# A change to a kernel

A Trainium2 kernel in Tile for eight cores. Each change is traced through the code before it is run; then its result is given, and at the end why.

## The inputs

From the reference program:

~~~python
kernel_name = 'mk_decoder_postln_d1_seqx_r4_303fdc'
~~~

The reference program's inputs, by name, type and shape, before any split over the cores:

~~~text
x: bfloat16 [32, 256, 256]
ctx_1024: bfloat16 [32, 256, 256]
L0_attn_Wq: bfloat16 [256, 256]
L0_attn_Wf: bfloat16 [256, 256]
L0_attn_Wi: bfloat16 [256, 256]
L0_attn_g_weight: bfloat16 [256]
L0_attn_Wo: bfloat16 [256, 256]
L0_xattn_w_kv: bfloat16 [256, 2048]
L0_xattn_w_q: bfloat16 [256, 1024]
L0_xattn_w_out1: bfloat16 [1024, 256]
L0_xattn_w_out2: bfloat16 [256, 256]
L0_xattn_gamma: bfloat16 [256]
L0_ffn_gate_w: bfloat16 [256, 8]
L0_ffn_gate_b: bfloat16 [8]
L0_ffn_w1: bfloat16 [8, 256, 512]
L0_ffn_b1: bfloat16 [8, 512]
L0_ffn_w2: bfloat16 [8, 512, 256]
L0_ffn_b2: bfloat16 [8, 256]
~~~

## The kernel

This version passes the check below. Lines that stand in the diff are not repeated here, as marked.

~~~python
# ... lines 1 to 3 stand in the diff
F32 = mybir.dt.float32
U16 = mybir.dt.uint16
A = mybir.ActivationFunctionType
OP = mybir.AluOpType
# ... lines 8 to 103 stand in the diff
            V.tensor_copy(dst, pt[:])
# ... lines 105 to 188 stand in the diff
                Kv = K[:].rearrange("p f (n two h) -> p f n two h", two=2, h=h)
                Av = Ah.rearrange("p f (n two) -> p f n two", two=2)
# ... lines 191 to 266 stand in the diff
            ms = sm.tile([128, 4], F32, name="ms", tag="ms")
# ... lines 268 to 276 stand in the diff
                        T.matmul(p[:, i2], oT[:, hf, i * 128:(i + 1) * 128], wo1g[:, hf], start=hf == 0, stop=hf == 1)
# ... lines 278 to 335 stand in the diff
                        T.matmul(p[:, i2], r1[:, k, i * 128:(i + 1) * 128], wu2[:, k], start=k == 0, stop=k == 1)
                for i2 in range(2):
                    i = j * 2 + i2
                    st = sm.tile([128, 6], F32, name="st2", tag="stx")
# ... lines 340 to 354 stand in the diff
            lg = sm.tile([128, 4, 8], F32, name="lg", tag="lg")
            lt = sm.tile([128, 4, 8], F32, name="lt", tag="lt")
            t8 = sm.tile([128, 4, 8], F32, name="t8", tag="t8")
            ex = sm.tile([128, 4, 8], F32, name="ex", tag="ex")
            mk = sm.tile([128, 4, 8], F32, name="mk", tag="mk")
            sd = sm.tile([128, 4], F32, name="sd", tag="sd")
            w = sm.tile([128, 4, 8], F32, name="w", tag="w")
            wb = sm.tile([128, 4, 8], BF, name="wb", tag="wb")
            V.tensor_tensor(lg[:], pl[:], gtb[:].unsqueeze(1).to_broadcast([128, 4, 8]), OP.add)
            V.tensor_tensor(lt[:], lg[:], tie[:].unsqueeze(1).to_broadcast([128, 4, 8]), OP.add)
            for i in range(4):
                V.max(t8[:, i], lt[:, i])
            V.tensor_tensor(ex[:], lg[:], t8[:, :, 0:1].to_broadcast([128, 4, 8]), OP.subtract)
            S.activation(ex[:], ex[:], A.Exp)
            V.tensor_reduce(sd[:], ex[:], X, OP.add)
            V.reciprocal(sd[:], sd[:])
            V.tensor_tensor(mk[:], lt[:], t8[:, :, 1:2].to_broadcast([128, 4, 8]), OP.is_ge)
# ... lines 372 to 405 stand in the diff
                            T.matmul(p[:, i2], hT[:, k, i * 128:(i + 1) * 128], w2[:, e, k], start=k == 0, stop=k == 3)
# ... lines 407 to 427 stand in the diff
~~~

## The check

Each version is built for the chip and then run in the instruction-level simulator with its race detector on. The run must end, and the outputs must be finite and agree with the reference within bounds. A version can fail by a data race, a semaphore race, a deadlock, NaN or inf, wrong values, a read of memory that it has not written, or a refusal by the build. The simulator fills memory that was never written with NaN and refuses most reads of bytes that still belong to an earlier tile. Tile gives a tile its slot at its first write; tiles of one tag take their slots in the order in which the code first writes them, while other ready work may be reordered; a deadlock over slots is found when the kernel is built. The race detector takes semaphore waits and drains, with what follows from them, as order. Queue order serves between TensorE's matmuls and transposes, except in the row-tile case below; on another engine it does not order a compute instruction's write after an earlier compute instruction's read, whatever the distance. It also counts as data races, when nothing orders them, two engines on one PSUM bank and 32-partition quadrant, reads included; two matmuls from different row tiles of one tiling mode into one bank and quadrant; and two Pool instructions in which different Q7 cores both read or both write the same 16 partitions, the cores being counted from each operand's start partition. A wait on an engine's compute instruction covers its earlier compute instructions. Most reads of SBUF or PSUM bytes last written under another tensor's name are refused, padding included.

## Change 1, to the kernel above

~~~diff
--- before.py
+++ after.py
@@ -1,3 +1,4 @@
+import contextlib
 import numpy as np
 from concourse import mybir
 BF = mybir.dt.bfloat16
@@ -8,96 +9,113 @@
 X = mybir.AxisListType.X
 C_Q = 0.5 * 32 ** -0.5
 LN_EPS = 1e-5
-LEVELS = (1, 2, 4, 8, 16)
 def input_shard_spec():
     s = (("core_a", "core_b", "hbm"), None, None)
     return {"x": s, "ctx_1024": s}
 def level_masks():
     s = np.arange(32)[:, None]
     t = np.arange(32)[None, :]
-    ms = [s == t]
-    for h in LEVELS:
-        ms.append((s // (2 * h) == t // (2 * h)) & ((s // h) % 2 == 0) & ((t // h) % 2 == 1))
-    m = np.stack(ms, axis=1).astype(np.uint16)
-    return np.tile(m, (4, 1, 1))
+    def lev(h):
+        return (s // (2 * h) == t // (2 * h)) & ((s // h) % 2 == 0) & ((t // h) % 2 == 1)
+    ms = [s == t, lev(1), lev(2), lev(4) | lev(8) | lev(16)]
+    return np.tile(np.stack(ms, axis=1).astype(np.uint16), (4, 1, 1))
 def kernel(tc, ins, outs):
     nc = tc.nc
     V, S, G, T = nc.vector, nc.scalar, nc.gpsimd, nc.tensor
     out = outs[0]
-    import contextlib
     with contextlib.ExitStack() as es:
         cst = es.enter_context(tc.sbuf_pool(name="cst", bufs=1))
         wk = es.enter_context(tc.sbuf_pool(name="wk", bufs=2))
         sm = es.enter_context(tc.sbuf_pool(name="sm", bufs=4))
-        mst = contextlib.ExitStack()
-        mid = mst.enter_context(tc.sbuf_pool(name="mid", bufs=1))
-        psA = es.enter_context(tc.psum_pool(name="psA", bufs=4))
-        psS = es.enter_context(tc.psum_pool(name="psS", bufs=2))
-        def bank(shape, dt=F32):
-            return psA.tile(shape, dt, name="pA", tag="pA")
-        def bank2(shape, dt=F32):
-            return psS.tile(shape, dt, name="pS", tag="pS")
+        ps = es.enter_context(tc.psum_pool(name="ps", bufs=1))
+        glst = contextlib.ExitStack()
+        gl = glst.enter_context(tc.sbuf_pool(name="gl", bufs=1))
+        NB = {"g": 4, "s": 2, "o": 2}
+        def bank(tag, shape, dt=F32):
+            return ps.tile(shape, dt, name="p" + tag, tag="p" + tag, bufs=NB[tag])
+        def merge(*streams):
+            live = [[0.0, i, g] for i, g in enumerate(streams)]
+            while live:
+                live.sort(key=lambda u: (u[0], u[1]))
+                try:
+                    live[0][0] = next(live[0][2])
+                except StopIteration:
+                    live.pop(0)
         xt = cst.tile([128, 8, 256], BF, name="xt", tag="xt")
         ct = cst.tile([128, 8, 256], BF, name="ct", tag="ct")
-        nc.sync.dma_start(out=xt[:], in_=ins["x"].rearrange("b (i p) d -> p (b i) d", p=128))
         wq1 = cst.tile([128, 2, 256], BF, name="wq1")
         wf1 = cst.tile([128, 2, 256], BF, name="wf1")
         wi1 = cst.tile([128, 2, 256], BF, name="wi1")
         wo1 = cst.tile([128, 2, 256], BF, name="wo1")
-        for t, n in ((wq1, "L0_attn_Wq"), (wf1, "L0_attn_Wf"), (wi1, "L0_attn_Wi"), (wo1, "L0_attn_Wo")):
-            nc.scalar.dma_start(out=t[:], in_=ins[n].rearrange("(k p) n -> p k n", p=128))
-        ident = cst.tile([128, 128], BF, name="ident")
-        idt = nc.inline_tensor(np.eye(128, dtype=np.float32), name="identf")
-        nc.gpsimd.dma_start(out=ident[:], in_=idt[:])
-        mask = cst.tile([128, 6, 32], U16, name="mask")
-        mt = nc.inline_tensor(level_masks().reshape(128, 192), name="lmask")
-        nc.gpsimd.dma_start(out=mask[:].rearrange("p a b -> p (a b)"), in_=mt[:])
-        nc.sync.dma_start(out=ct[:], in_=ins["ctx_1024"].rearrange("b (i p) d -> p (b i) d", p=128))
-        wkv = mid.tile([128, 2, 2048], BF, name="wkv")
-        nc.sync.dma_start(out=wkv[:], in_=ins["L0_xattn_w_kv"].rearrange("(k p) n -> p k n", p=128))
-        gw = cst.tile([128, 2], BF, name="gw")
-        nc.gpsimd.dma_start(out=gw[:], in_=ins["L0_attn_g_weight"].rearrange("(k p) -> p k", p=128))
-        wq2 = mid.tile([128, 2, 1024], BF, name="wq2")
-        nc.sync.dma_start(out=wq2[:], in_=ins["L0_xattn_w_q"].rearrange("(k p) n -> p k n", p=128))
-        wu1 = mid.tile([128, 8, 256], BF, name="wu1")
-        nc.sync.dma_start(out=wu1[:], in_=ins["L0_xattn_w_out1"].rearrange("(k p) n -> p k n", p=128))
-        wu2 = mid.tile([128, 2, 256], BF, name="wu2")
-        nc.sync.dma_start(out=wu2[:], in_=ins["L0_xattn_w_out2"].rearrange("(k p) n -> p k n", p=128))
-        gam = cst.tile([128, 256], BF, name="gam")
-        nc.gpsimd.dma_start(out=gam[:], in_=ins["L0_xattn_gamma"][:].partition_broadcast(128))
-        gtw = cst.tile([128, 2, 8], BF, name="gtw")
-        nc.gpsimd.dma_start(out=gtw[:], in_=ins["L0_ffn_gate_w"].rearrange("(k p) n -> p k n", p=128))
-        gtb = cst.tile([128, 8], BF, name="gtb")
-        nc.gpsimd.dma_start(out=gtb[:], in_=ins["L0_ffn_gate_b"][:].partition_broadcast(128))
-        b1r = cst.tile([32, 128], BF, name="b1r")
-        nc.gpsimd.dma_start(out=b1r[:], in_=ins["L0_ffn_b1"].rearrange("e (m p) -> (e m) p", p=128))
-        b2r = cst.tile([8, 256], BF, name="b2r")
-        nc.gpsimd.dma_start(out=b2r[:], in_=ins["L0_ffn_b2"][:, :])
+        wkv = gl.tile([128, 2, 2048], BF, name="wkv")
+        wq2 = cst.tile([128, 2, 1024], BF, name="wq2")
+        wu1 = cst.tile([128, 8, 256], BF, name="wu1")
+        wu2 = cst.tile([128, 2, 256], BF, name="wu2")
         w1 = cst.tile([128, 8, 2, 512], BF, name="w1")
         w2 = cst.tile([128, 8, 4, 256], BF, name="w2")
+        gw = cst.tile([128, 2], BF, name="gw")
+        gam = cst.tile([128, 256], BF, name="gam")
+        gtw = cst.tile([128, 2, 8], BF, name="gtw")
+        gtb = cst.tile([128, 8], BF, name="gtb")
+        b1r = cst.tile([32, 128], BF, name="b1r")
+        b2r = cst.tile([8, 256], BF, name="b2r")
+        mask = cst.tile([128, 4, 32], U16, name="mask")
+        mt = nc.inline_tensor(level_masks().reshape(128, 128), name="lmask")
+        def wload(eng, t, n):
+            eng.dma_start(out=t[:], in_=ins[n].rearrange("(k p) n -> p k n", p=128))
+        xs = ins["x"].rearrange("b (i p) d -> p (b i) d", p=128)
+        nc.sync.dma_start(out=xt[:, 0:4], in_=xs[:, 0:4])
+        wload(nc.scalar, wf1, "L0_attn_Wf")
+        wload(nc.scalar, wq1, "L0_attn_Wq")
+        wload(nc.sync, wi1, "L0_attn_Wi")
+        nc.sync.dma_start(out=mask[:].rearrange("p a b -> p (a b)"), in_=mt[:])
+        cs = ins["ctx_1024"].rearrange("b (i p) d -> p (b i) d", p=128)
+        nc.sync.dma_start(out=ct[:, 0:4], in_=cs[:, 0:4])
+        wload(nc.sync, wkv, "L0_xattn_w_kv")
+        nc.sync.dma_start(out=ct[:, 4:8], in_=cs[:, 4:8])
+        wload(nc.sync, wo1, "L0_attn_Wo")
+        nc.sync.dma_start(out=gw[:], in_=ins["L0_attn_g_weight"].rearrange("(k p) -> p k", p=128))
+        nc.sync.dma_start(out=xt[:, 4:8], in_=xs[:, 4:8])
+        wload(nc.sync, wq2, "L0_xattn_w_q")
+        wload(nc.sync, wu1, "L0_xattn_w_out1")
+        wload(nc.sync, wu2, "L0_xattn_w_out2")
+        nc.sync.dma_start(out=gam[:], in_=ins["L0_xattn_gamma"][:].partition_broadcast(128))
+        wload(nc.sync, gtw, "L0_ffn_gate_w")
+        nc.sync.dma_start(out=gtb[:], in_=ins["L0_ffn_gate_b"][:].partition_broadcast(128))
+        nc.sync.dma_start(out=b1r[:], in_=ins["L0_ffn_b1"].rearrange("e (m p) -> (e m) p", p=128))
+        nc.sync.dma_start(out=b2r[:], in_=ins["L0_ffn_b2"][:, :])
         for e in range(8):
             nc.sync.dma_start(out=w1[:, e], in_=ins["L0_ffn_w1"][e].rearrange("(k p) n -> p k n", p=128))
             nc.sync.dma_start(out=w2[:, e], in_=ins["L0_ffn_w2"][e].rearrange("(k p) n -> p k n", p=128))
+        ident = cst.tile([128, 128], BF, name="ident")
+        G.memset(ident[:], 0.0)
+        G.affine_select(out=ident[:], in_=ident[:], compare_op=OP.not_equal, fill=1.0, base=0, pattern=[[-1, 128]], channel_multiplier=1)
         ones = cst.tile([128, 1], BF, name="ones")
-        V.memset(ones[:], 1.0)
+        G.memset(ones[:], 1.0)
         mhalf = cst.tile([128, 8], F32, name="mhalf")
         G.memset(mhalf[:], -0.5)
         tie = cst.tile([128, 8], F32, name="tie")
         for e in range(8):
             G.memset(tie[:, e:e + 1], -e * 2.0 ** -22)
+        V2 = [cst.tile([128, 4, 16, 65], BF, name=f"V2{g}") for g in range(2)]
+        for g in range(2):
+            G.memset(V2[g][:, :, :, 64:65], 1.0)
+        kT = [cst.tile([128, 8, 512], BF, name=f"kT{g}") for g in range(2)]
+        ATf = gl.tile([128, 4, 8, 128], BF, name="ATf")
         gwf = cst.tile([128, 2], F32, name="gwf")
-        V.tensor_copy(gwf[:], gw[:])
         wo1g = cst.tile([128, 2, 256], BF, name="wo1g")
-        for k in range(2):
-            V.tensor_scalar(wo1g[:, k], wo1[:, k], gwf[:, k:k + 1], None, OP.mult)
-        pb = bank([128, 32], BF)
-        T.transpose(pb[:], b1r[:], ident[0:32, 0:32])
         b1c = cst.tile([128, 32], F32, name="b1c")
-        V.tensor_copy(b1c[:], pb[:])
+        def late_consts():
+            V.tensor_copy(gwf[:], gw[:])
+            for k in range(2):
+                V.tensor_scalar(wo1g[:, k], wo1[:, k], gwf[:, k:k + 1], None, OP.mult)
+            pb = bank("o", [128, 32], BF)
+            T.transpose(pb[:], b1r[:], ident[0:32, 0:32])
+            V.tensor_copy(b1c[:], pb[:])
         def rstd_of(dst, src, n):
             G.tensor_tensor(dst, src, mhalf[:, 0:n], OP.pow)
-        def transposed(src, dst, tt0, ntt):
-            pt = bank([128, 2, ntt * 128], BF)
+        def transposed(tag, src, dst, tt0, ntt, eng=None):
+            pt = bank(tag, [128, 2, ntt * 128], BF)
             for cb in range(2):
                 for i in range(ntt):
                     T.transpose(pt[:, cb, i * 128:(i + 1) * 128], src[:, tt0 + i, cb * 128:(cb + 1) * 128], ident[:])
@@ -105,84 +123,87 @@
         x1 = cst.tile([128, 8, 256], BF, name="x1")
         x2 = cst.tile([128, 8, 256], BF, name="x2", tag="xt")
         mine = cst.tile([128, 8, 256], BF, name="mine", tag="ct")
-        ATf = [mid.tile([128, 4, 8, 128], BF, name=f"ATf{g}") for g in range(2)]
-        for g in range(2):
-            G.memset(ATf[g][:], 0.0)
-        V2 = [mid.tile([128, 4, 16, 65], BF, name=f"V2{g}") for g in range(2)]
-        for g in range(2):
-            G.memset(V2[g][:, :, :, 64:65], 1.0)
-        kT = [mid.tile([128, 8, 512], BF, name=f"kT{g}") for g in range(2)]
-        def layernorm_to(dst, y, g, tag):
-            mv = sm.tile([128, 4, 2], F32, name="mv", tag="mv" + tag)
-            for i in range(4):
+        def layernorm_to(dst, y, tag, n=4):
+            mv = sm.tile([128, n, 2], F32, name="mv", tag="mv" + tag)
+            for i in range(n):
                 st = sm.tile([128, 6], F32, name="st", tag="st" + tag)
-                V.bn_stats(st[:], y[:, i])
+                V.bn_stats(st[:], y(i))
                 V.bn_aggr(mv[:, i], st[:])
-            ve = sm.tile([128, 4], F32, name="ve", tag="ve" + tag)
+            ve = sm.tile([128, n], F32, name="ve", tag="ve" + tag)
             V.tensor_scalar(ve[:], mv[:, :, 1], LN_EPS, None, OP.add)
-            rs = sm.tile([128, 4], F32, name="rs", tag="rs" + tag)
-            rstd_of(rs[:], ve[:], 4)
-            for i in range(4):
-                V.tensor_scalar(dst(i), y[:, i], mv[:, i, 0:1], rs[:, i:i + 1], OP.subtract, OP.mult)
+            rs = sm.tile([128, n], F32, name="rs", tag="rs" + tag)
+            rstd_of(rs[:], ve[:], n)
+            for i in range(n):
+                V.tensor_scalar(dst(i), y(i), mv[:, i, 0:1], rs[:, i:i + 1], OP.subtract, OP.mult)
         def kv_proj(g):
             cT = wk.tile([128, 2, 512], BF, name="cT", tag="xT", bufs=3)
-            transposed(ct, cT[:], g * 4, 4)
+            transposed("o", ct, cT[:], g * 4, 4)
             for hp in range(8):
-                p = bank([128, 512])
+                p = bank("s", [128, 512])
                 for k in range(2):
                     T.matmul(p[:], wkv[:, k, hp * 128:(hp + 1) * 128], cT[:, k], start=k == 0, stop=k == 1)
                 S.copy(kT[g][:, hp], p[:])
+                yield (hp + 1) / 16
             for tt in range(4):
                 for n in range(2):
-                    p = bank([128, 8, 64])
+                    p = bank("s", [128, 8, 64])
                     for k in range(2):
                         T.matmul(p[:].rearrange("p a b -> p (a b)"), cT[:, k, tt * 128:(tt + 1) * 128],
                                  wkv[:, k, 1024 + n * 512:1024 + (n + 1) * 512], start=k == 0, stop=k == 1)
                     S.copy(V2[g][:, tt, n * 8:(n + 1) * 8, 0:64], p[:])
+                    yield (9 + tt * 2 + n) / 16
         def gla(g):
+            N = 22
             xT = wk.tile([128, 2, 512], BF, name="xT", tag="xT", bufs=3)
-            transposed(xt, xT[:], g * 4, 4)
-            Q = wk.tile([128, 2, 512], BF, name="Q", tag="Q")
-            K = wk.tile([128, 2, 512], BF, name="K", tag="K")
-            a = wk.tile([128, 2, 512], F32, name="a", tag="a", bufs=1)
-            v = wk.tile([128, 4, 256], BF, name="v", tag="v")
+            transposed("o", xt, xT[:], g * 4, 4)
+            Q = gl.tile([128, 2, 512], BF, name="Q", tag="Q", bufs=2)
+            K = gl.tile([128, 2, 512], BF, name="K", tag="K", bufs=2)
+            a = gl.tile([128, 2, 512], F32, name="a", tag="a")
+            v = gl.tile([128, 4, 256], BF, name="v", tag="v", bufs=2)
             for hf in range(2):
-                p = bank([128, 512])
+                p = bank("g", [128, 512])
                 for k in range(2):
                     T.matmul(p[:], wf1[:, k, hf * 128:(hf + 1) * 128], xT[:, k], start=k == 0, stop=k == 1)
-                th = wk.tile([128, 512], F32, name="th", tag="th", bufs=2)
+                th = gl.tile([128, 512], F32, name="th", tag="th", bufs=2)
                 S.activation(th[:], p[:], A.Tanh, scale=0.5)
                 G.tensor_scalar(a[:, hf], th[:], 0.5, 0.5, OP.mult, OP.add)
                 V.tensor_scalar(K[:, hf], th[:], -0.5, 0.5, OP.mult, OP.add)
-                p = bank([128, 512])
+                p = bank("g", [128, 512])
                 for k in range(2):
                     T.matmul(p[:], wq1[:, k, hf * 128:(hf + 1) * 128], xT[:, k], start=k == 0, stop=k == 1)
-                tq = wk.tile([128, 512], F32, name="tq", tag="th", bufs=2)
+                tq = gl.tile([128, 512], F32, name="tq", tag="th", bufs=2)
                 S.activation(tq[:], p[:], A.Tanh, scale=0.5)
                 V.scalar_tensor_tensor(Q[:, hf], tq[:], 1.0, p[:], OP.add, OP.mult)
+                yield (1 + hf) / N
             for t2 in range(2):
-                p = bank([128, 2, 256])
+                p = bank("o", [128, 2, 256])
                 for j in range(2):
                     tt = t2 * 2 + j
                     for k in range(2):
                         T.matmul(p[:, j], xT[:, k, tt * 128:(tt + 1) * 128], wi1[:, k], start=k == 0, stop=k == 1)
                 S.copy(v[:, t2 * 2:t2 * 2 + 2], p[:])
-            AT32 = wk.tile([128, 4, 8, 32], BF, name="AT32", tag="AT32")
+            yield 3 / N
+            AT32 = gl.tile([128, 4, 8, 32], BF, name="AT32", tag="AT32", bufs=2)
             G.memset(AT32[:], 0.0)
+            if g == 0:
+                G.memset(ATf[:], 0.0)
             def idx(b, hf, i):
                 return (b * 2 + hf) * 2 + i
-            def small_level(li):
-                for hd in range(4):
-                    r = slice(hd * 32, hd * 32 + 32)
-                    p = bank([128, 8, 32])
-                    for b in range(2):
-                        for hf in range(2):
-                            for i in range(2):
-                                for c in range(4):
-                                    t0 = b * 256 + i * 128 + c * 32
-                                    T.matmul(p[c * 32:c * 32 + 32, idx(b, hf, i)], K[r, hf, t0:t0 + 32], Q[r, hf, t0:t0 + 32],
-                                             start=True, stop=True, tile_position=(hd * 32, c * 32))
-                    V.copy_predicated(AT32[:, hd], mask[:, li].unsqueeze(1).to_broadcast([128, 8, 32]), p[:])
+            BHI = [(b, hf, i) for b in range(2) for hf in range(2) for i in range(2)]
+            def pairs(p, hd, h):
+                r = slice(hd * 32, hd * 32 + 32)
+                for b, hf, i in BHI:
+                    for c in range(4):
+                        t0 = b * 256 + i * 128 + c * 32
+                        if h <= 4:
+                            blocks = [(32, 0, 32)]
+                        else:
+                            blocks = [(j * 2 * h + h, j * 2 * h + h, j * 2 * h + 2 * h) for j in range(32 // (2 * h))]
+                        for m, ta, tb in blocks:
+                            T.matmul(p[c * 32:c * 32 + m, idx(b, hf, i), ta:tb], K[r, hf, t0:t0 + m], Q[r, hf, t0 + ta:t0 + tb],
+                                     start=True, stop=True, tile_position=(hd * 32, c * 32))
+            def put(p, hd, li):
+                V.copy_predicated(AT32[:, hd], mask[:, li].unsqueeze(1).to_broadcast([128, 8, 32]), p[:])
             def update(h, Ah):
                 n = 512 // (2 * h)
                 Qv = Q[:].rearrange("p f (n two h) -> p f n two h", two=2, h=h)
@@ -191,76 +212,97 @@
                 for hf in range(2):
                     V.tensor_tensor(Qv[:, hf, :, 1], Qv[:, hf, :, 1], Av[:, hf, :, 0].unsqueeze(2).to_broadcast([128, n, h]), OP.mult)
                     G.tensor_tensor(Kv[:, hf, :, 0], Kv[:, hf, :, 0], Av[:, hf, :, 1].unsqueeze(2).to_broadcast([128, n, h]), OP.mult)
-                A2 = wk.tile([128, 2, n], F32, name="A2", tag=f"A{h}", bufs=1)
+                if h == 64:
+                    return None
+                A2 = gl.tile([128, 2, n], F32, name="A2", tag=f"A{h}")
                 G.tensor_tensor(A2[:], Av[:, :, :, 0], Av[:, :, :, 1], OP.mult)
                 return A2[:]
-            small_level(0)
+            def plain(h, li):
+                for hd in range(4):
+                    p = bank("g", [128, 8, 32])
+                    pairs(p, hd, h)
+                    put(p, hd, li)
+            plain(0, 0)
+            yield 4 / N
             V.tensor_tensor(Q[:], Q[:], a[:], OP.mult)
-            Ah = a[:]
-            for li, h in enumerate(LEVELS):
-                small_level(li + 1)
-                Ah = update(h, Ah)
+            yield 5 / N
+            plain(1, 1)
+            yield 6 / N
+            Ah = update(1, a[:])
+            yield 7 / N
+            plain(2, 2)
+            yield 8 / N
+            Ah = update(2, Ah)
+            yield 9 / N
+            pg = [bank("g", [128, 8, 32]) for _ in range(4)]
+            for hd in range(4):
+                pairs(pg[hd], hd, 4)
+            Ah = update(4, Ah)
+            yield 10 / N
+            for hd in range(4):
+                pairs(pg[hd], hd, 8)
+            Ah = update(8, Ah)
+            yield 11 / N
+            for hd in range(4):
+                pairs(pg[hd], hd, 16)
+                put(pg[hd], hd, 3)
+            Ah = update(16, Ah)
+            yield 12 / N
             for c in range(4):
                 r = slice(c * 32, c * 32 + 32)
-                V.tensor_copy(ATf[g][r, :, :, c * 32:c * 32 + 32], AT32[r])
+                V.tensor_copy(ATf[r, :, :, c * 32:c * 32 + 32], AT32[r])
+            yield 13 / N
             for hd in range(4):
                 r = slice(hd * 32, hd * 32 + 32)
-                p = bank([128, 8, 32])
-                for b in range(2):
-                    for hf in range(2):
-                        for i in range(2):
-                            for c in (0, 2):
-                                t0 = b * 256 + i * 128 + c * 32
-                                T.matmul(p[c * 32:c * 32 + 32, idx(b, hf, i)], K[r, hf, t0:t0 + 32], Q[r, hf, t0 + 32:t0 + 64],
-                                         start=True, stop=True, tile_position=(hd * 32, c * 32))
+                p = bank("g", [128, 8, 32])
+                for b, hf, i in BHI:
+                    for c in (0, 2):
+                        t0 = b * 256 + i * 128 + c * 32
+                        T.matmul(p[c * 32:c * 32 + 32, idx(b, hf, i)], K[r, hf, t0:t0 + 32], Q[r, hf, t0 + 32:t0 + 64],
+                                 start=True, stop=True, tile_position=(hd * 32, c * 32))
                 for c in (0, 2):
                     r = slice(c * 32, c * 32 + 32)
-                    S.copy(ATf[g][r, hd, :, (c + 1) * 32:(c + 2) * 32], p[r])
+                    S.copy(ATf[r, hd, :, (c + 1) * 32:(c + 2) * 32], p[r])
             Ah = update(32, Ah)
+            yield 14 / N
             for hd in range(4):
                 r = slice(hd * 32, hd * 32 + 32)
-                p = bank([64, 8, 64])
-                for b in range(2):
-                    for hf in range(2):
-                        for i in range(2):
-                            t0 = b * 256 + i * 128
-                            T.matmul(p[:, idx(b, hf, i)], K[r, hf, t0:t0 + 64], Q[r, hf, t0 + 64:t0 + 128],
-                                     start=True, stop=True, tile_position=(hd * 32, 0))
-                S.copy(ATf[g][0:64, hd, :, 64:128], p[:])
-            Ah = update(64, Ah)
-            AT128 = wk.tile([128, 4, 4, 128], BF, name="AT128", tag="AT128", bufs=1)
+                p = bank("g", [64, 8, 64])
+                for b, hf, i in BHI:
+                    t0 = b * 256 + i * 128
+                    T.matmul(p[:, idx(b, hf, i)], K[r, hf, t0:t0 + 64], Q[r, hf, t0 + 64:t0 + 128],
+                             start=True, stop=True, tile_position=(hd * 32, 0))
+                S.copy(ATf[0:64, hd, :, 64:128], p[:])
+            update(64, Ah)
+            yield 15 / N
+            AT128 = gl.tile([128, 4, 4, 128], BF, name="AT128", tag="AT128")
             for hd in range(4):
                 r = slice(hd * 32, hd * 32 + 32)
-                p = bank([128, 4, 128])
+                p = bank("g", [128, 4, 128])
                 for b in range(2):
                     for hf in range(2):
                         t0 = b * 256
                         T.matmul(p[:, b * 2 + hf], K[r, hf, t0:t0 + 128], Q[r, hf, t0 + 128:t0 + 256],
                                  start=True, stop=True, tile_position=(hd * 32, 0))
                 S.copy(AT128[:, hd], p[:])
-            oT = wk.tile([128, 2, 512], BF, name="oT", tag="oT", bufs=1)
-            oq = wk.tile([128, 2, 512], BF, name="oq", tag="oq", bufs=1)
+            yield 16 / N
+            oT = gl.tile([128, 2, 512], BF, name="oT", tag="oT")
+            oq = gl.tile([128, 2, 512], BF, name="oq", tag="oq")
             for hf in range(2):
-                p = bank([128, 2, 256])
-                for b in range(2):
+                p = bank("g", [128, 2, 256])
+                def av(b, lo, hi, vt, rhs, start, stop):
                     for hd in range(4):
                         c0 = hf * 128 + hd * 32
-                        r = slice(hd * 32, hd * 32 + 32)
-                        T.matmul(p[r, b, 0:128], v[:, b * 2, c0:c0 + 32], ATf[g][:, hd, idx(b, hf, 0)], start=True, stop=True,
+                        T.matmul(p[hd * 32:hd * 32 + 32, b, lo:hi], v[:, vt, c0:c0 + 32], rhs(hd), start=start, stop=stop,
                                  tile_position=(0, hd * 32))
-                    for hd in range(4):
-                        c0 = hf * 128 + hd * 32
-                        r = slice(hd * 32, hd * 32 + 32)
-                        T.matmul(p[r, b, 128:256], v[:, b * 2 + 1, c0:c0 + 32], ATf[g][:, hd, idx(b, hf, 1)], start=True, stop=False,
-                                 tile_position=(0, hd * 32))
-                    for hd in range(4):
-                        c0 = hf * 128 + hd * 32
-                        r = slice(hd * 32, hd * 32 + 32)
-                        T.matmul(p[r, b, 128:256], v[:, b * 2, c0:c0 + 32], AT128[:, hd, b * 2 + hf], start=False, stop=True,
-                                 tile_position=(0, hd * 32))
+                for b in range(2):
+                    av(b, 0, 128, b * 2, lambda hd: ATf[:, hd, idx(b, hf, 0)], True, True)
+                    av(b, 128, 256, b * 2 + 1, lambda hd: ATf[:, hd, idx(b, hf, 1)], True, False)
+                    av(b, 128, 256, b * 2, lambda hd: AT128[:, hd, b * 2 + hf], False, True)
                 S.activation(oq[:, hf], p[:].rearrange("p a b -> p (a b)"), A.Square)
-                S.copy(oT[:, hf], p[:].rearrange("p a b -> p (a b)"))
-            pss = bank([128, 4])
+                V.tensor_copy(oT[:, hf], p[:].rearrange("p a b -> p (a b)"))
+                yield (17 + hf) / N
+            pss = bank("g", [128, 4])
             for i in range(4):
                 for hf in range(2):
                     T.matmul(pss[:, i:i + 1], oq[:, hf, i * 128:(i + 1) * 128], ones[:], start=hf == 0, stop=hf == 1)
@@ -268,9 +310,9 @@
             V.tensor_scalar(ms[:], pss[:], 1.0 / 256, 1e-5 / C_Q ** 2, OP.mult, OP.add)
             rr = sm.tile([128, 4], F32, name="rr", tag="rr")
             rstd_of(rr[:], ms[:], 4)
-            y = wk.tile([128, 4, 256], F32, name="y1", tag="y", bufs=1)
+            y = wk.tile([128, 4, 256], F32, name="y1", tag="y", bufs=2)
             for j in range(2):
-                p = bank([128, 2, 256])
+                p = bank("g", [128, 2, 256])
                 for i2 in range(2):
                     i = j * 2 + i2
                     for hf in range(2):
@@ -278,58 +320,70 @@
                 for i2 in range(2):
                     i = j * 2 + i2
                     V.scalar_tensor_tensor(y[:, i], p[:, i2], rr[:, i:i + 1], xt[:, g * 4 + i], OP.mult, OP.add)
-            layernorm_to(lambda i: x1[:, g * 4 + i], y, g, "1")
+                yield (20 + j) / N
+            layernorm_to(lambda i: x1[:, g * 4 + i], lambda i: y[:, i], "1")
+            yield 1.0
         def xattn(g):
+            N = 8 + 32 + 6
+            done = 0
             xT = wk.tile([128, 2, 512], BF, name="x1T", tag="xT", bufs=3)
-            transposed(x1, xT[:], g * 4, 4)
+            transposed("o", x1, xT[:], g * 4, 4)
             qT = wk.tile([128, 8, 512], BF, name="qT", tag="qT", bufs=1)
             for hp in range(8):
-                p = bank([128, 512])
+                p = bank("s", [128, 512])
                 for k in range(2):
                     T.matmul(p[:], wq2[:, k, hp * 128:(hp + 1) * 128], xT[:, k], start=k == 0, stop=k == 1)
                 V.tensor_copy(qT[:, hp], p[:])
+                done += 1
+                yield done / N
             aT = wk.tile([128, 8, 512], BF, name="aT", tag="aT", bufs=1)
             for b in range(2):
-                att = wk.tile([128, 2, 16, 64], BF, name="att", tag="att", bufs=1)
+                att = wk.tile([128, 2, 16, 64], BF, name="att", tag="att", bufs=2)
                 for hq in range(4):
-                    po = [bank([128, 4, 65]) for _ in range(2)]
+                    po = [bank("o", [128, 4, 65]) for _ in range(2)]
                     for h2 in range(2):
                         hp = hq * 2 + h2
-                        p = bank2([128, 2, 2, 256])
+                        pp = [bank("s", [128, 2, 256]) for _ in range(2)]
                         for jt in range(2):
                             for e in range(2):
                                 r = slice(e * 64, e * 64 + 64)
-                                T.matmul(p[:, e, jt], kT[g][r, hp, b * 256 + jt * 128:b * 256 + jt * 128 + 128],
+                                T.matmul(pp[e][:, jt], kT[g][r, hp, b * 256 + jt * 128:b * 256 + jt * 128 + 128],
                                          qT[r, hp, b * 256:b * 256 + 256], start=True, stop=True)
-                        P = wk.tile([128, 2, 2, 256], BF, name="P", tag="P", bufs=2)
-                        S.activation(P[:], p[:], A.Exp, scale=0.125)
-                        for it in range(2):
-                            for e in range(2):
+                        P = []
+                        for e in range(2):
+                            P.append(wk.tile([128, 2, 256], BF, name="P", tag="P", bufs=4))
+                            S.activation(P[e][:], pp[e][:], A.Exp, scale=0.125)
+                        for e in range(2):
+                            for it in range(2):
                                 for jt in range(2):
-                                    T.matmul(po[it][:, h2 * 2 + e], P[:, e, jt, it * 128:it * 128 + 128],
+                                    T.matmul(po[it][:, h2 * 2 + e], P[e][:, jt, it * 128:it * 128 + 128],
                                              V2[g][:, b * 2 + jt, hp * 2 + e], start=jt == 0, stop=jt == 1)
+                        done += 2
+                        yield done / N
                     for it in range(2):
                         rc = sm.tile([128, 4], F32, name="rc", tag="rc")
                         V.reciprocal(rc[:], po[it][:, :, 64])
                         V.tensor_tensor(att[:, it, hq * 4:hq * 4 + 4], po[it][:, :, 0:64],
                                         rc[:].unsqueeze(2).to_broadcast([128, 4, 64]), OP.mult)
                 for it in range(2):
-                    pt = bank([128, 8, 128], BF)
+                    pt = bank("o", [128, 8, 128], BF)
                     for kb in range(8):
                         T.transpose(pt[:, kb], att[:, it, kb * 2:kb * 2 + 2].rearrange("p a b -> p (a b)"), ident[:])
                     V.tensor_copy(aT[:, :, (b * 2 + it) * 128:(b * 2 + it + 1) * 128], pt[:])
             r1 = wk.tile([128, 2, 512], BF, name="r1", tag="r1", bufs=1)
             for m in range(2):
-                p = bank([128, 512])
+                p = bank("s", [128, 512])
                 for k in range(8):
                     T.matmul(p[:], wu1[:, k, m * 128:(m + 1) * 128], aT[:, k], start=k == 0, stop=k == 7)
                 S.activation(r1[:, m], p[:], A.Relu)
-            y = wk.tile([128, 4, 256], F32, name="y2", tag="y", bufs=1)
+                done += 1
+                yield done / N
+            y = wk.tile([128, 4, 256], F32, name="y2", tag="y", bufs=2)
             mv = sm.tile([128, 4, 2], F32, name="mv2", tag="mvx")
             ve = sm.tile([128, 4], F32, name="ve2", tag="vex")
             rs = sm.tile([128, 4], F32, name="rs2", tag="rsx")
             for j in range(2):
-                p = bank([128, 2, 256])
+                p = bank("o", [128, 2, 256])
                 for i2 in range(2):
                     i = j * 2 + i2
                     for k in range(2):
@@ -340,15 +394,18 @@
                     V.bn_stats(st[:], p[:, i2])
                     V.bn_aggr(mv[:, i], st[:])
                     V.scalar_tensor_tensor(y[:, i], p[:, i2], mv[:, i, 0:1], gam[:], OP.subtract, OP.mult)
+                done += 1
+                yield done / N
             V.tensor_scalar(ve[:], mv[:, :, 1], 1e-5, None, OP.add)
             rstd_of(rs[:], ve[:], 4)
             for i in range(4):
                 V.scalar_tensor_tensor(y[:, i], y[:, i], rs[:, i:i + 1], x1[:, g * 4 + i], OP.mult, OP.add)
-            layernorm_to(lambda i: x2[:, g * 4 + i], y, g, "2")
+            layernorm_to(lambda i: x2[:, g * 4 + i], lambda i: y[:, i], "2")
+            yield 1.0
         def moe(g):
             xT = wk.tile([128, 2, 512], BF, name="x2T", tag="xT", bufs=3)
-            transposed(x2, xT[:], g * 4, 4)
-            pl = bank([128, 4, 8])
+            transposed("g", x2, xT[:], g * 4, 4)
+            pl = bank("g", [128, 4, 8])
             for i in range(4):
                 for k in range(2):
                     T.matmul(pl[:, i], xT[:, k, i * 128:(i + 1) * 128], gtw[:, k], start=k == 0, stop=k == 1)
@@ -372,34 +429,33 @@
             V.tensor_tensor(ex[:], ex[:], mk[:], OP.mult)
             V.tensor_tensor(w[:], ex[:], sd[:].unsqueeze(2).to_broadcast([128, 4, 8]), OP.mult)
             V.tensor_copy(wb[:], w[:])
-            pw = bank([8, 4, 128], BF)
+            pw = bank("g", [8, 4, 128], BF)
             for i in range(4):
                 T.transpose(pw[:, i], wb[:, i], ident[:])
             wT = sm.tile([8, 4, 128], BF, name="wT", tag="wT")
             V.tensor_copy(wT[:], pw[:])
-            acc = wk.tile([128, 4, 256], F32, name="acc", tag="y", bufs=1)
+            yield 0.05
+            acc = wk.tile([128, 4, 256], F32, name="acc", tag="y", bufs=2)
             for j in range(2):
-                p = bank([128, 2, 256])
+                p = bank("g", [128, 2, 256])
                 for i2 in range(2):
                     T.matmul(p[:, i2], wT[:, j * 2 + i2], b2r[:], start=True, stop=True)
                 V.tensor_tensor(acc[:, j * 2:j * 2 + 2], p[:], x2[:, g * 4 + j * 2:g * 4 + j * 2 + 2], OP.add)
+            yield 0.08
             for e in range(8):
                 hT = wk.tile([128, 4, 512], BF, name="hT", tag="hT")
-                for m2 in range(2):
-                    p = bank2([128, 2, 512])
-                    for mm in range(2):
-                        m = m2 * 2 + mm
-                        for k in range(2):
-                            T.matmul(p[:, mm], w1[:, e, k, m * 128:(m + 1) * 128], xT[:, k], start=k == 0, stop=k == 1)
-                    for mm in range(2):
-                        m = m2 * 2 + mm
-                        bias = b1c[:, e * 4 + m:e * 4 + m + 1]
-                        if m in (0, 1, 2):
-                            S.activation(hT[:, m], p[:, mm], A.Relu, bias=bias)
-                        else:
-                            V.tensor_scalar(hT[:, m], p[:, mm], bias, 0.0, OP.add, OP.max)
+                for m in range(4):
+                    p = bank("g", [128, 512])
+                    for k in range(2):
+                        T.matmul(p[:], w1[:, e, k, m * 128:(m + 1) * 128], xT[:, k], start=k == 0, stop=k == 1)
+                    bias = b1c[:, e * 4 + m:e * 4 + m + 1]
+                    if m != 3:
+                        S.activation(hT[:, m], p[:], A.Relu, bias=bias)
+                    else:
+                        V.tensor_scalar(hT[:, m], p[:], bias, 0.0, OP.add, OP.max)
+                    yield 0.08 + 0.9 * (e * 6 + m + 1) / 48
                 for j in range(2):
-                    p = bank([128, 2, 256])
+                    p = bank("g", [128, 2, 256])
                     for i2 in range(2):
                         i = j * 2 + i2
                         for k in range(4):
@@ -407,21 +463,33 @@
                     for i2 in range(2):
                         i = j * 2 + i2
                         V.scalar_tensor_tensor(acc[:, i], p[:, i2], w[:, i, e:e + 1], acc[:, i], OP.mult, OP.add)
-            layernorm_to(lambda i: mine[:, g * 4 + i], acc, g, "3")
-        kv_proj(0)
-        gla(0)
-        gla(1)
-        kv_proj(1)
-        xattn(0)
-        xattn(1)
-        moe(0)
-        moe(1)
-        mst.close()
+                    if e == 7:
+                        t0 = g * 4 + j * 2
+                        layernorm_to(lambda i: mine[:, t0 + i], lambda i: acc[:, j * 2 + i], "3", n=2)
+                    yield 0.08 + 0.9 * (e * 6 + 5 + j) / 48
+        merge(gla(0), kv_proj(0))
+        late_consts()
+        merge(xattn(0), gla(1), kv_proj(1))
+        glst.close()
+        merge(xattn(1), moe(0))
         evp = es.enter_context(tc.sbuf_pool(name="evp", bufs=1))
-        every = evp.tile([128, 8, 2048], BF, name="every")
-        with tc.collective(replica_groups=[list(range(8))], shared_outs=[every[:]], sems=1) as cc:
-            (recv,) = cc.sems
-            cc.remote_dma_broadcast_einops(every[:], mine[:].rearrange("p a b -> p (a b)"), remote_sem=recv, repeat="R p f -> S p R f")
-            cc.wait_inc(recv, 16, acquire=[every[:]])
-        nc.sync.dma_start(out=out.rearrange("(r b) (i p) d -> p r (b i) d", r=8, p=128),
-                          in_=every[:].rearrange("p r (t d) -> p r t d", d=256))
+        every = [evp.tile([128, 8, 512], BF, name=f"every{q}") for q in range(4)]
+        ov = out.rearrange("(r b) (i p) d -> p r (b i) d", r=8, p=128)
+        with tc.collective(replica_groups=[list(range(8))], shared_outs=[t[:] for t in every], sems=4) as cc:
+            def ship(q):
+                src = mine[:, q * 2:q * 2 + 2].rearrange("p a b -> p (a b)")
+                cc.remote_dma_broadcast_einops(every[q][:], src, remote_sem=cc.sems[q], repeat="R p f -> S p R f")
+            def land(q):
+                cc.wait_inc(cc.sems[q], 16, acquire=[every[q][:]])
+                for t in range(2):
+                    eng = nc.sync if t else nc.scalar
+                    eng.dma_start(out=ov[:, :, q * 2 + t], in_=every[q][:, :, t * 256:(t + 1) * 256])
+            ship(0)
+            ship(1)
+            land(0)
+            land(1)
+            merge(moe(1))
+            ship(2)
+            ship(3)
+            land(2)
+            land(3)
~~~

### Trace

1. The diff, hunk by hunk.
- Masks: six levels become four (`s == t`, `lev(1)`, `lev(2)`, `lev(4) | lev(8) | lev(16)`); `mask` is `[128, 4, 32]`.
- Pools: `psA`/`psS` become one pool `ps` with tags g (4 banks), s (2), o (2). `mid` becomes `gl`; `merge` interleaves generators.
- Loads are reordered. `ident` is made by `G.memset` and `G.affine_select`. `V2` and `kT` move to `cst`, and `ATf` becomes a single tile.
- `gwf`, `wo1g` and `b1c` are filled in a new function, `late_consts`.
- `layernorm_to` takes `y` as a function and a count `n`.
- `kv_proj`, `gla`, `xattn` and `moe` become generators. Levels 4, 8 and 16 share one bank per head.
- `xattn` uses one-bank score tiles; `moe` uses one-bank tiles and normalizes per half.
- Tail: a new call order, and four broadcasts on four semaphores.

2. Masks and level packing. At h=4, `blocks = [(32, 0, 32)]` writes all of each 32x32 block. At h=8, the blocks are (8, 8, 16) and (24, 24, 32). At h=16 there is one, (16, 16, 32). Does a later write destroy a wanted earlier value? Level 4 wants, for t in 28..31, rows 24..27; the h=8 block writes rows 0..23 only. Level 8 wants rows 16..23 for t in 24..31; h=16 writes rows 0..15. For t in 12..15, level 4 wants rows 8..11 and h=8 writes rows 0..7. Every wanted value survives, and `start=True` overwrites rather than adds. Each head has its own bank `pg[hd]`, so no two row tiles write one bank. Closed.

3. PSUM banks. The tags sum to 4 + 2 + 2 = 8 banks, each tile at most 2 KiB (`[128, 512]` F32 is exactly 2 KiB; `[128, 4, 65]` F32 is 1040 bytes). Can slots deadlock? `pg` takes all four g slots, with no other g tile first written before `put`. In `xattn`, `po` holds both o slots across `yield done / N`. Its first such yield is at 10/46 = 0.217. The o tiles of `gla(1)` come at its start and between 2/22 = 0.091 and 3/22 = 0.136; `merge` always advances the smallest value, so these precede `po` (entered at 8/46 = 0.174). `kv_proj(1)` takes its o tile at 0. The s tiles in `xattn` are consumed before each yield. No cycle appears.

4. Space in bytes per partition.
- `cst`: 94560, from activations and weights 54272, small constants and `ident` 1984, `V2` 16640, `kT` 16384, `gwf`/`wo1g`/`b1c` 1184, and `x1` 4096.
- `wk`: xT 6144, qT 8192, aT 8192, att 8192, P 4096, y 8192, r1 2048, hT 8192, in all 53248.
- `gl`: wkv 8192, ATf 8192, Q, K, a, v, th and AT32 24576, the A tags 4032, AT128 4096, oT and oq 4096, in all 53184.
- `sm`, four slots a tag: about 9984, of which wT is 4096.

The sum is 210976, against about 208 KiB (212992). It fits by about 2 KiB. `evp` needs 4 x 8192 = 32768 after `glst.close()`, less than the 53184 given back.

5. Shared `ATf`. `if g == 0: G.memset(ATf[:], 0.0)` clears it once. Does `gla(1)` see stale entries? Each group rewrites the four diagonal 32-blocks, the two 32-offset blocks and the `[0:64, 64:128]` block; the rest stays zero. Old values are all replaced, and the accesses are on one tile, so Tile orders the rewrite after the reads of group 0. Closed.

6. `late_consts`: who writes `wo1g` before its first read? The only write is `V.tensor_scalar(wo1g[:, k], wo1[:, k], gwf[:, k:k + 1], None, OP.mult)`, now inside `late_consts()`. The read is in `gla`, in the `y1` loop: `T.matmul(p[:, i2], oT[:, hf, i * 128:(i + 1) * 128], wo1g[:, hf], start=hf == 0, stop=hf == 1)`, an unchanged line that lies before the `yield (20 + j) / N`.

7. Running the call order. The calls are `merge(gla(0), kv_proj(0))`, then `late_consts()`, then `merge(xattn(0), gla(1), kv_proj(1))`. `merge` loops `while live:` and drops a stream only at `StopIteration`. So its first call returns only after `gla(0)` has passed every yield: 1/22, ..., 18/22, then j=0 with its four `wo1g` matmuls, 20/22, j=1 with four more, 21/22, and 1.0. Eight matmuls reading `wo1g` are issued before `late_consts` issues any write to it.

8. Could something order the write ahead? Tile derives dependencies from accesses in the order the code makes them. A read followed by a write gives a write-after-read edge, so the `V.tensor_scalar` has to come after the matmuls. `wo1g = cst.tile(...)` itself writes nothing, and a tile gets its slot only at a first write. `wo1` arrives by DMA, but it is a different tile. No generator laziness helps: the bodies run inside `next`, and `gla(0)` is exhausted first. The read is of bytes never written, on every schedule.

9. `b1c` in the same function: its readers are in `moe`, after `late_consts`. Closed. `ones`, `mhalf` and `ident` are written before `gla(0)` begins.

10. Tail. `ship(0)` and `ship(1)` read `mine[:, 0:4]`, which `moe(0)` wrote; `ship(2)` and `ship(3)` read `mine[:, 4:8]`, after `merge(moe(1))`. Each has its own semaphore and its own `every[q]`. `mine` shares tag ct with `ct`, whose last reader is `kv_proj(1)`, before `moe(0)`. No fault is seen in the printed lines.

11. Weighing. The packing, banks, space and tail show no fault. The read of `wo1g` by `gla(0)` ahead of its only write is certain and comes first in the code. The forecast is a read of unwritten memory; should the read be let through, the NaN fill would spread into `y1` and the outputs, but the unwritten read is met first.

Verdict before the run: it reads memory that it has not written, or goes out of bounds (chance of passing: 3 in 100).

### Result

The version read memory that it had not written, or went out of bounds.

~~~text
concourse.bass_interp.WorkerFailure: Worker process crashed during simulation: 1 (exit code 1), 2 (exit code 1), 3 (exit code 1), 4 (exit code 1), 5 (exit code 1), 6 (exit code 1), 7 (exit code 1), 8 (exit code 1)
Worker 1 raised RuntimeError: Attempt to read data for sbuf tensor wo1g_189 (id: 35) accessed memory that's uninitialized
(The other workers' errors are in this exception's `raised`, and on stderr.)
~~~

## Trying a fix

Steps 6 to 8 found it: `wo1g_189` in the message is the `wo1g` that `gla(0)` reads before `late_consts()` fills it. A repair has to put that fill before the `y1` matmuls; calling it inside `gla(0)` at 16/22 keeps it late, as the change wanted.

~~~diff
--- before.py
+++ after.py
@@ -286,4 +286,6 @@
                                  start=True, stop=True, tile_position=(hd * 32, 0))
                 S.copy(AT128[:, hd], p[:])
+            if g == 0:
+                late_consts()
             yield 16 / N
             oT = gl.tile([128, 2, 512], BF, name="oT", tag="oT")
@@ -469,5 +471,4 @@
                     yield 0.08 + 0.9 * (e * 6 + 5 + j) / 48
         merge(gla(0), kv_proj(0))
-        late_consts()
         merge(xattn(0), gla(1), kv_proj(1))
         glst.close()
~~~

Both slices of `wo1g` are now written before the first `y1` matmul in code order, and the function still runs once, before `moe` reads `b1c`. Its one o bank is consumed at once; no other o tile is open then, and no space is added. The remaining risk is a fault that the first one hid, such as in the four broadcasts. Recounting the SBUF total and the slot order in the merged streams shows no fault. Chance of passing: 80 in 100.

The patched version passed the check.

The pass confirms that the early call closes the read and that no second fault stopped the version; it was not run on a chip. The patch cures the fault. It also brings the `b1c` work forward: the `T.transpose` of `b1r` now stands amid `gla(0)`. Filling only `gwf` and `wo1g` there, and `b1c` at the old call, would also put every write before its first read (not run).

## Why change 1 failed

A tile has to be written, in code order, before it is read. This comes from the check and from the way Tile builds its dependencies: a later write waits for an earlier read, never the reverse. Before the change the scaling loop stood in the set-up code, ahead of every `gla` call. On a chip the matmuls would multiply by whatever bytes that SBUF holds, so group 0's values need not be right (not run).

The trace in hindsight. The forecast was right, and steps 6 to 8 decided it. Step 4's `cst` total of 94560 agrees with the shapes when recounted. Step 3's order of the o tiles holds too: those of `gla(1)` end at 3/22 = 0.136, and `po` is entered at 8/46 = 0.174. Step 11's NaN spread did not show, since the read was refused first. The workers crashed during simulation, so the build had already accepted the slots and the space of steps 3 and 4. Steps 2, 5 and 10 are borne out only by the patched version passing. Step 9 follows from the printed order of the calls; the patched version makes its call to `late_consts` earlier, so its pass does not test the old place.

To carry over. When set-up code is moved into a function called later, list each tile it writes and find that tile's first read in the new call order, running any generator to its end where it is drained before the call.
